# A change to a kernel

A Trainium2 kernel in raw Bass for eight cores. Each change is traced through the code before it is run; then its result is given, and at the end why.

## The inputs

From the reference program:

~~~python
kernel_name = 'mk_prb_d1_jaxref_2048_abe282'
def setup_inputs(seed: int = 0):
    np.random.seed(seed)
    _w = jnp.asarray
    def _L0_attn_setup():
        import jax, jax.numpy as jnp
        import numpy as np
        E, H, KVH, D = (2048, 16, 4, 128)
        HG, R, SYM, VAN = (12, 32, 4, 4)
        BASE = 10000
        EPS = 1e-06
        def _rms_norm(x, w):
            return x * jax.lax.rsqrt(jnp.mean(x * x, axis=-1, keepdims=True) + EPS) * w
        def _rotate_half(x):
            x1, x2 = jnp.split(x, 2, axis=-1)
            return jnp.concatenate([-x2, x1], axis=-1)
        def _rope(q, k):
            S = q.shape[2]
            inv_freq = 1.0 / BASE ** (jnp.arange(0, D, 2, dtype=jnp.float32) / D)
            t = jnp.arange(S, dtype=jnp.float32)
            freqs = jnp.outer(t, inv_freq)
            emb = jnp.concatenate([freqs, freqs], axis=-1)
            cos = jnp.cos(emb)[None, None].astype(q.dtype)
            sin = jnp.sin(emb)[None, None].astype(q.dtype)
            return (q * cos + _rotate_half(q) * sin, k * cos + _rotate_half(k) * sin)
        key = jax.random.key(seed)
        ks = jax.random.split(key, 9)
        B, S = (1, 2048)
        std = 0.02
        return {'x': jax.random.normal(ks[0], (B, S, E), jnp.float32), 'Wq': jax.random.normal(ks[1], (E, E), jnp.float32) * std, 'Wk': jax.random.normal(ks[2], (KVH * D, E), jnp.float32) * std, 'Wv': jax.random.normal(ks[3], (KVH * D, E), jnp.float32) * std, 'Wo': jax.random.normal(ks[4], (E, E), jnp.float32) * std, 'q_norm_w': jnp.ones((D,), jnp.float32), 'k_norm_w': jnp.ones((D,), jnp.float32), 'Wrq': jax.random.normal(ks[5], (HG * R, E), jnp.float32) * 0.01, 'Wrk': jax.random.normal(ks[6], (HG * R, E), jnp.float32) * 0.01, 'graph_scale': jax.random.normal(ks[7], (HG,), jnp.float32) * 0.1}
    _L0_attn_in = _L0_attn_setup()
    def _L0_ffn_setup():
        import jax, jax.numpy as jnp
        import numpy as np
        key = jax.random.key(seed)
        k1, k2, k3, k4, k5 = jax.random.split(key, 5)
        B, L, H, N = (2, 2048, 2048, 8192)
        x = jax.random.normal(k1, (B, L, H), dtype=jnp.float32)
        W0 = jax.random.normal(k2, (N, H), dtype=jnp.float32) * (1.0 / np.sqrt(H))
        bias0 = jax.random.normal(k3, (N,), dtype=jnp.float32) * 0.02
        W1 = jax.random.normal(k4, (H, N), dtype=jnp.float32) * (1.0 / np.sqrt(N))
        bias1 = jax.random.normal(k5, (H,), dtype=jnp.float32) * 0.02
        return {'x': x, 'W0': W0, 'bias0': bias0, 'W1': W1, 'bias1': bias1}
    _L0_ffn_in = _L0_ffn_setup()
    _d = {
        "L0_attn_x": _L0_attn_in["x"],
        "L0_attn_Wq": _L0_attn_in["Wq"],
        "L0_attn_Wk": _L0_attn_in["Wk"],
        "L0_attn_Wv": _L0_attn_in["Wv"],
        "L0_attn_Wo": _L0_attn_in["Wo"],
        "L0_attn_q_norm_w": _L0_attn_in["q_norm_w"],
        "L0_attn_k_norm_w": _L0_attn_in["k_norm_w"],
        "L0_attn_Wrq": _L0_attn_in["Wrq"],
        "L0_attn_Wrk": _L0_attn_in["Wrk"],
        "L0_attn_graph_scale": _L0_attn_in["graph_scale"],
        "L0_ffn_W0": _L0_ffn_in["W0"],
        "L0_ffn_bias0": _L0_ffn_in["bias0"],
        "L0_ffn_W1": _L0_ffn_in["W1"],
        "L0_ffn_bias1": _L0_ffn_in["bias1"],
    }
    _x0 = _d["L0_attn_x"]
    _d["L0_attn_x"] = jax.random.normal(jax.random.fold_in(jax.random.key(seed), 1), (8, 2048, 2048), dtype=_x0.dtype)
    del _x0
    return _d
~~~

## The kernel

This version passes the check below. Parts that the changes do not touch are left out, as marked.

~~~python
import contextlib
import numpy as np
import ml_dtypes
import concourse.bass as bass
import concourse.mybir as mybir
from concourse.bass_utils import run_bass_kernel_spmd
F32 = mybir.dt.float32
BF16 = mybir.dt.bfloat16
AF = mybir.ActivationFunctionType
ALU = mybir.AluOpType
AX = mybir.AxisListType
BFD = ml_dtypes.bfloat16
E = 2048
H = 16
KVH = 4
D = 128
HG = 12
SYM = 4
NEC = 16
WBS = 4
CBS = 8
LAG = 3
O_LAG = 17
INV_SQRT_D = float(1.0 / np.sqrt(np.float32(128.0)))
C_NEGC, C_EPSLN, C_EPSRMS, C_INV_E, C_INV_D, C_HALF, C_ZERO, C_ONE, C_NEGH, C_NEG1 = range(10)
class Use:
    def __init__(self, slot, load, released_by):
        self.slot = slot
        self.load = load
        self.released_by = released_by
def weight_plan(NN):
    load, held, done = [0] * (WBS + 3), [None] * (WBS + 3), {}
    plan = {}
    def use(key, slot):
        load[slot] += 1
        before = held[slot]
        done[key[0]] = done.get(key[0], 0) + 1
        held[slot] = (key[0], done[key[0]])
        plan[key] = Use(slot, 16 * load[slot], before)
# ... lines 40 to 55 left out
def build(S):
    NT = S // 128
    NSC = S // 512
    nc = bass.Bass("TRN2", target_bir_lowering=False)
    d_x = nc.dram_tensor("x", [S, E], F32, kind="ExternalInput").ap()
    d_xT = nc.dram_tensor("xT", [E, S], F32, kind="ExternalInput").ap()
    d_wq = nc.dram_tensor("wq", [H, 128, NEC, 128], F32, kind="ExternalInput").ap()
    d_wk = nc.dram_tensor("wk", [KVH, 128, NEC, 128], F32, kind="ExternalInput").ap()
    d_wv = nc.dram_tensor("wv", [128, 4, 4, 512], F32, kind="ExternalInput").ap()
    d_wrq = nc.dram_tensor("wrq", [3, 128, NEC, 128], F32, kind="ExternalInput").ap()
    d_wrk = nc.dram_tensor("wrk", [3, 128, NEC, 128], F32, kind="ExternalInput").ap()
    d_wo = nc.dram_tensor("wo", [16, 128, NEC, 128], F32, kind="ExternalInput").ap()
    d_w0 = nc.dram_tensor("w0", [64, 128, NEC, 128], F32, kind="ExternalInput").ap()
    d_w1 = nc.dram_tensor("w1", [16, 128, 64, 128], F32, kind="ExternalInput").ap()
    d_qnw = nc.dram_tensor("qnw", [128, 1], F32, kind="ExternalInput").ap()
    d_knw = nc.dram_tensor("knw", [128, 1], F32, kind="ExternalInput").ap()
    d_cos = nc.dram_tensor("costab", [128, S], F32, kind="ExternalInput").ap()
    d_sin = nc.dram_tensor("sintab", [128, S], F32, kind="ExternalInput").ap()
    d_rotm = nc.dram_tensor("rotm", [128, 128], BF16, kind="ExternalInput").ap()
    d_ident = nc.dram_tensor("ident", [128, 128], BF16, kind="ExternalInput").ap()
    d_mask = nc.dram_tensor("maskbuf", [128, 128], BF16, kind="ExternalInput").ap()
    d_gs = nc.dram_tensor("gs2", [128, 3], F32, kind="ExternalInput").ap()
    d_hm = nc.dram_tensor("headmask", [128, 4], F32, kind="ExternalInput").ap()
    d_b0 = nc.dram_tensor("b0r", [128, 64], F32, kind="ExternalInput").ap()
    d_b1 = nc.dram_tensor("b1r", [128, 16], F32, kind="ExternalInput").ap()
    d_cst = nc.dram_tensor("cst", [128, 10], F32, kind="ExternalInput").ap()
    d_onesm = nc.dram_tensor("onesm", [128, 128], BF16, kind="ExternalInput").ap()
    d_y1sp = nc.dram_tensor("y1sp", [E, S], BF16, kind="Internal").ap()
    d_xsp = nc.dram_tensor("xsp", [2, 128, NEC * 512], BF16, kind="Internal").ap()
    d_out = nc.dram_tensor("outT", [E, S], F32, kind="ExternalOutput").ap()
    NN = NSC * H
    KT_O = 0
    V_O = KT_O + 4 * S
    RSQ_O = V_O + NT * 512
    RSK_O = RSQ_O + 3 * S
    QT_O = RSK_O + 3 * S
    AT_O = QT_O + 4 * 512
    P_O = AT_O + 2 * 16 * 512
    WB_O = P_O + 4 * 2048
    TK_O = WB_O + WBS * 2048
    ARENA = 64 * 1024
    XS_O = V_O
    KQSQ_O = P_O
    KRAW_O = P_O + 3 * 512
    KT1_O = P_O + 6 * 512
    KT2_O = P_O + 9 * 512
    KLN_O = P_O + 10 * 512
    KRS_O = P_O + 12 * 512
    plan = weight_plan(NN)
    cx = contextlib.ExitStack()
    EC = cx.enter_context
    xnT = EC(nc.sbuf_tensor("xnT", [128, NEC * S], BF16))
    ar = EC(nc.sbuf_tensor("ar", [128, ARENA], BF16))
    xst = ar[:, XS_O:XS_O + 2 * 4096].bitcast(F32)
    tmp = EC(nc.sbuf_tensor("tmp", [128, 6 * 1024], BF16))
# ... lines 111 to 122 left out
    krs = ar[:, KRS_O:KRS_O + 2048].bitcast(F32)
    klnb = ar[:, KLN_O:KLN_O + 1024].bitcast(F32)
    cstS = EC(nc.sbuf_tensor("cstS", [128, 10], F32))
    qnwS = EC(nc.sbuf_tensor("qnwS", [128, 2], F32))
    knwS = EC(nc.sbuf_tensor("knwS", [128, 1], F32))
    hmS = EC(nc.sbuf_tensor("hmS", [128, 4], F32))
    gsS = EC(nc.sbuf_tensor("gsS", [128, 4], F32))
    b0S = EC(nc.sbuf_tensor("b0S", [128, 64], F32))
    b1S = EC(nc.sbuf_tensor("b1S", [128, 16], F32))
    lnS = EC(nc.sbuf_tensor("lnS", [128, 16], F32))
    rotmS = EC(nc.sbuf_tensor("rotmS", [128, 128], BF16))
    identS = EC(nc.sbuf_tensor("identS", [128, 128], BF16))
    onesmS = EC(nc.sbuf_tensor("onesmS", [128, 128], BF16))
    maskS = EC(nc.sbuf_tensor("maskS", [128, 128], BF16))
    statS = EC(nc.sbuf_tensor("statS", [128, 128], F32))
    scb = [EC(nc.psum_tensor("sc%d" % i, [128, 1024], F32)) for i in range(2)]
    ps = [scb[i // 2][:, i % 2 * 512:(i % 2 + 1) * 512] for i in range(4)]
    ps += [EC(nc.psum_tensor("ps%d" % i, [128, 512], F32))[:, :] for i in range(4, 8)]
    trb = [ps[i].bitcast(BF16) for i in (6, 7)]
    def sem(name):
        return EC(nc.semaphore(name))
# ... lines 144 to 162 left out
    s_gs = sem("gshalf_done")
# ... lines 164 to 173 left out
    s_rev = sem("r_evicted")
    s_vmm = sem("v_matmuls_done")
# ... lines 176 to 182 left out
    s_qt1 = sem("q_cos_product_done")
    s_rot = sem("q_rot_matmul_done")
    s_qt2 = sem("q_sin_product_done")
    s_qT = sem("q_rope_done")
    s_kT = sem("k_rope_done")
    s_z = sem("head_rows_ready")
    s_sc = sem("score_piece_done")
    s_mall = sem("row_max_ready")
    s_max = sem("negated_max_ready")
    s_d = sem("max_step_ready")
    s_exp = sem("exp_done")
    s_w = sem("piece_weights_done")
    s_scl = sem("row_scaled")
# ... lines 196 to 211 left out
    LN_SLOT = {0: 0, 2: 1, 4: 2, 6: 3}
    def xn(ec, t):
        return (t // 512) * NEC * 512 + ec * 512 + t % 512
    def slot_at(slot):
        return WB_O + slot * 2048 if slot < WBS else AT_O + (12288, 8192, 10240)[slot - WBS]
    def tab_at(i):
        return TK_O + i % 2 * 1024
    def pieces(u):
        out = []
        for r in range(2):
            L = 128 * (u // 32 * 4 + u % 2 * 2 + r + 1)
            if L <= 1024:
                out.append((r, 0, L))
            else:
                m = 512 if L <= 1280 else 1024
                out += [(r, 0, m), (r, m, L)]
        return out
    first_piece = [0]
    for u in range(2 * NN):
        first_piece.append(first_piece[-1] + len(pieces(u)))
    def row_len(u, r):
        return 128 * (u // 32 * 4 + u % 2 * 2 + r + 1)
    def p_at(u, r):
        if u < 32:
            return P_O + u % 4 * 1024 + r * 512
        if u < 64:
            return P_O + u % 4 * 2048 + r * 1024
        return u % 4 // 2 * 4096 + r * 2048 + (8192 if u % 2 else P_O)
    def p_in(u):
        return xnT if u >= 64 and u % 2 else ar
    def p_freed(u):
        if u >= 68 or 4 <= u < 32 or 36 <= u < 64:
            return u - 4
        return {32: 29, 33: 31, 64: 61, 66: 63}.get(u)
    def pt_of(v):
        w = row_len(v, 1) * 2 - 128
        if v < 32:
            o = P_O + 4096 + v % 4 * 1024
            return ar[:, o:o + w]
        o = v % 4 * 2048 if v < 64 else v % 2 * 4096
        return xnT[:, o:o + w]
    def pt_freed(v):
        if v >= 64:
            return {64: 62, 65: 64}.get(v, v - 1)
        return v - 3 if v % 32 >= 4 else 0
    def batches(v):
        return (row_len(v, 1) // 128 + 3) // 4
# ... lines 259 to 261 left out
    def by_vector(v, b):
        return v >= 64 and b == 1
    def batch_out(v, b):
        pt = pt_of(v)
        x, y = b * 1024, min(b * 1024 + 1024, row_len(v, 1) * 2 - 128)
        return pt[:, x:y], trb[1][:, 0:y - x]
    def stat(u, i, n=1, step=1):
        o = u % 4 * 32 + i
        return statS[:, o:o + n * step:step]
    def v_bank(tt):
        return ps[tt % 4] if tt < 4 else ps[6]
    def z_at(i):
        return (AT_O + 14336 if i < 16 else WB_O + 6144) + i % 4 * 512
    def z_head(i):
        return i // 16 * H + (i % 16 // 2 if i % 16 < 2 * SYM else i % 16 - SYM)
    def z_first(n):
        return n // H * 16 + (n % H * 2 if n % H < SYM else n % H + SYM)
    def o_bank(o):
        return ps[6] if o < 48 else ps[5 + o % 2]
    def wb(u, i):
        return ar[:, slot_at(u.slot) + i * 128:slot_at(u.slot) + (i + 1) * 128]
    def cring(n):
        return xnT[:, (n + 4) % CBS * 2048:((n + 4) % CBS + 1) * 2048]
    def released(u):
        stage, n = u.released_by
        if stage == "k":
            return s_kr, 30 + n
        if stage == "r":
            return s_kr, 35 + n
        if stage == "v":
            return s_vmm, 16
        return {"q": s_qmm, "o": s_omm}[stage], n
    def xn_half(t, half):
        o = t // 4 * NEC * 512 + half * 8 * 512
        return xnT[:, o:o + 8 * 512].rearrange("p (e t) -> p e t", t=512)[:, :, t % 4 * 128:t % 4 * 128 + 128]
    def ln_at(t):
        return t % 2 * 8
    def ffn_done(n):
        p, r = n // 128, n % 128
        if r < 64:
            return s_w0mm, 2 * (64 * p + r + 1)
        return s_w1blk, 64 * p + r - 63
    def sync_program(e):
        for t in range(NT):
            if t >= 2:
                e.wait_ge(s_norm, t - 1)
            e.dma_start(xst[:, t % 2 * 2048:(t % 2 + 1) * 2048],
                        d_x[t * 128:(t + 1) * 128, :]).then_inc(s_feed[t % 2], 16)
        for half in range(2):
            e.wait_ge(s_xev[half], NT)
        for c in range(2):
            e.dma_start(d_xsp[c, :, :], xnT[:, c * NEC * 512:(c + 1) * NEC * 512]).then_inc(s_xsp, 16)
        def out_tile(n):
            p, eoc, c = n // 32, n % 32 // 2, n % 2
            c += 2 * (1 - p)
            return slice(eoc * 128, (eoc + 1) * 128), slice(c * 512, (c + 1) * 512)
        def store(n):
            r, k = out_tile(n)
            e.wait_ge(s_f2, n + 1)
            e.dma_start(d_out[r, k], fst[:, 512 + n % 2 * 512:1024 + n % 2 * 512]).then_inc(s_out[n % 2], 16)
# ... lines 322 to 340 left out
    def vector_program(e):
        step = 0
        def normalise(t):
# ... lines 344 to 346 left out
            if t >= 2:
                e.wait_ge(s_norm, t - 1)
            e.reduce_sum(lnS[:, a:a + 1], xs, axis=AX.X).then_inc(s_sum, 1)
            e.wait_ge(s_sum, t + 1)
            e.wait_ge(s_sq, t + 1)
            e.tensor_scalar(lnS[:, a + 2:a + 4], lnS[:, a:a + 2], 1.0 / 2048.0, None,
                            ALU.mult).then_inc(s_mom, 1)
            e.wait_ge(s_mom, t + 1)
            e.scalar_tensor_tensor(lnS[:, a + 4:a + 5], lnS[:, a + 2:a + 3], lnS[:, a + 2:a + 3],
                                   lnS[:, a + 3:a + 4], ALU.mult, ALU.subtract).then_inc(s_var, 1)
            e.wait_ge(s_rs, t + 1)
            if t >= 2:
                e.wait_ge(s_xtr, 2 * t - 2)
            e.tensor_scalar(xnr[t % 2], xs, lnS[:, a + 2:a + 3], lnS[:, a + 6:a + 7],
                            ALU.subtract, ALU.mult).then_inc(s_norm, 1)
        def evict_xn(t):
            e.wait_ge(s_xtr, 2 * t + 2)
            e.tensor_copy(xn_half(t, 1), trb[1].rearrange("p (e t) -> p e t", t=128)).then_inc(s_xev[1], 1)
        for t in range(4):
            normalise(t)
            if t:
                evict_xn(t - 1)
        evict_xn(3)
        e.wait_ge(s_const, 160)
        e.tensor_scalar(gsS[:, 3:4], gsS[:, 0:1], 0.5, None, ALU.mult).then_inc(s_gs, 1)
        e.tensor_scalar(qnwS[:, 1:2], qnwS[:, 0:1], INV_SQRT_D, None, ALU.mult).then_inc(s_qw, 1)
        for c in range(NSC):
            for s in range(10):
                if c < NSC - 1 and s in LN_SLOT:
                    normalise(4 * (c + 1) + LN_SLOT[s])
                if c < NSC - 1 and s - 3 in LN_SLOT:
                    evict_xn(4 * (c + 1) + LN_SLOT[s - 3])
                if 2 <= s <= 5:
# ... lines 380 to 387 left out
                    e.scalar_tensor_tensor(ar[:, raw:raw + 512], ps[(10 * c + k) % 4][:, :], knwS[:, 0:1],
                                           krs[:, n % 2 * 512:(n % 2 + 1) * 512],
                                           ALU.mult, ALU.mult).then_inc(s_kraw, 1)
                    e.wait_ge(s_kraw, n + 1)
                    if k == 0:
# ... lines 393 to 395 left out
                    e.tensor_tensor(ar[:, t1:t1 + 512], ar[:, raw:raw + 512],
                                    ar[:, tab_at(c):tab_at(c) + 512], ALU.mult).then_inc(s_kt1, 1)
                if 4 <= s <= 7:
                    k = s - 4
# ... lines 400 to 404 left out
                    e.tensor_tensor(ar[:, KT2_O:KT2_O + 512], ps[5],
                                    ar[:, tab_at(c) + 512:tab_at(c) + 1024],
                                    ALU.mult).then_inc(s_kt2, 1)
                    e.wait_ge(s_kt2, n + 1)
                    e.wait_ge(s_kt1, n + 1)
# ... lines 410 to 412 left out
        def scale_q(n):
            i = 4 + n // 16
            e.wait_ge(s_qrs, n + 1)
            if n:
                e.wait_ge(s_rot, n)
                e.wait_ge(s_qt1, n)
            e.scalar_tensor_tensor(qraw, ps[6], qnwS[:, 1:2], qrs, ALU.mult, ALU.mult).then_inc(s_qraw, 1)
            e.wait_ge(s_qraw, n + 1)
            if n % 16 == 0:
                e.wait_ge(s_tab[i % 2], 32 * (i // 2 + 1))
            if n:
                e.wait_ge(s_qT, n)
            e.tensor_tensor(qt1, qraw, ar[:, tab_at(i):tab_at(i) + 512], ALU.mult).then_inc(s_qt1, 1)
        def rotate_q(n):
            i = 4 + n // 16
            qo = QT_O + n % 4 * 512
            e.wait_ge(s_rot, n + 1)
            if n:
                e.wait_ge(s_qT, n)
            e.tensor_tensor(qt2, ps[5], ar[:, tab_at(i) + 512:tab_at(i) + 1024], ALU.mult).then_inc(s_qt2, 1)
            e.wait_ge(s_qt2, n + 1)
            e.wait_ge(s_qt1, n + 1)
            e.tensor_tensor(ar[:, qo:qo + 512], qt1, qt2, ALU.add).then_inc(s_qT, 1)
        def tiny(ins):
            nonlocal step
            ins.then_inc(s_dve, 1)
            step += 1
            e.wait_ge(s_dve, step)
# ... lines 441 to 453 left out
        def scale_row(u, r):
            L, p, t = row_len(u, r), p_at(u, r), p_in(u)
            m = pieces(u)[2 * r][2] if u >= 64 else L
            if m < L:
                e.tensor_scalar(t[:, p + m:p + L], t[:, p + m:p + L], stat(u, 27 + 2 * r), None, ALU.mult)
            e.tensor_scalar(t[:, p:p + m], t[:, p:p + m], stat(u, 26 + 2 * r), None, ALU.mult).then_inc(s_scl, 1)
        def evict_p(v, b):
            e.wait_ge(s_ptr, first_batch[v] + b + 1)
            if b == 1 and pt_freed(v):
                e.wait_ge(s_av, pt_freed(v))
            to, bank = batch_out(v, b)
            e.tensor_copy(to, bank).then_inc(s_pev, 1)
        e.wait_ge(s_qw, 1)
        scale_q(0)
# ... lines 468 to 470 left out
        for u in range(2 * NN):
# ... lines 472 to 475 left out
            for k, (r, a, b) in enumerate(cut):
                e.wait_ge(s_sc, pc + 1)
                e.tensor_reduce(stat(u, 2 * r + (a > 0)), scb[pc % 2][:, 0:b - a], axis=AX.X, op=ALU.max,
                                negate=True).then_inc(s_max, 1)
# ... lines 480 to 528 left out
    def scalar_program(e):
# ... lines 530 to 539 left out
            e.activation(lnS[:, a + 5:a + 6], lnS[:, a + 4:a + 5], AF.Ln, bias=cstS[:, C_EPSLN:C_EPSLN + 1],
                         scale=cstS[:, C_NEG1:C_NEG1 + 1]).then_inc(s_lnl, 1)
            e.wait_ge(s_lnl, t + 1)
            e.activation(lnS[:, a + 6:a + 7], lnS[:, a + 5:a + 6], AF.Exp,
                         scale=cstS[:, C_NEGH:C_NEGH + 1]).then_inc(s_rs, 1)
        e.dma_start(cstS[:, :], d_cst[:, :]).then_inc(s_cst, 16)
        for dst, csrc in ((qnwS[:, 0:1], d_qnw), (knwS, d_knw), (gsS[:, 0:3], d_gs), (hmS, d_hm), (b0S, d_b0), (b1S, d_b1),
                          (rotmS, d_rotm), (identS, d_ident), (onesmS, d_onesm), (maskS, d_mask)):
            e.dma_start(dst[:, :], csrc[:, :]).then_inc(s_const, 16)
        e.wait_ge(s_cst, 16)
        def evict_xn(t):
            e.wait_ge(s_xtr, 2 * t + 1)
            e.activation(xn_half(t, 0), trb[0].rearrange("p (e t) -> p e t", t=128), AF.Copy).then_inc(s_xev[0], 1)
# ... lines 553 to 556 left out
        evict_xn(3)
        e.wait_ge(s_gs, 1)
        for c in range(NSC):
            for s in range(10):
# ... lines 561 to 580 left out
                        e.wait_ge(s_kraw, n - 1)
                    e.activation(krs[:, n % 2 * 512:(n % 2 + 1) * 512], klnb, AF.Exp,
                                 scale=cstS[:, C_NEGH:C_NEGH + 1]).then_inc(s_krs, 1)
                if s >= 4:
                    i = s - 4
                    e.wait_ge(s_kr, 10 * c + s + 1)
                    if i < 3:
                        ro = RSQ_O + i * S + c * 512
                        e.activation(ar[:, ro:ro + 512], ps[(10 * c + s) % 4][:, :], AF.Copy).then_inc(s_rev, 1)
                    else:
                        ro = RSK_O + (i - 3) * S + c * 512
                        gcol = 3 if i == 3 else i - 3
                        e.activation(ar[:, ro:ro + 512], ps[(10 * c + s) % 4][:, :], AF.Identity,
                                     scale=gsS[:, gcol:gcol + 1]).then_inc(s_rev, 1)
        def evict_v(tt):
            e.wait_ge(s_vmm, tt + 1)
            if tt == 0:
                e.wait_ge(s_norm, NT)
            e.activation(ar[:, V_O + tt * 512:V_O + (tt + 1) * 512], v_bank(tt),
                         AF.Copy).then_inc(s_vev, 1)
        def square_q(n):
            e.wait_ge(s_qmm, n + 1)
            if n:
                e.wait_ge(s_dmm, n)
            else:
                e.wait_ge(s_xtr, 2 * NT)
            e.activation(qsq, ps[6], AF.Square).then_inc(s_qsq, 1)
        def rms_q(n):
            e.wait_ge(s_dmm, n + 1)
            if n:
                e.wait_ge(s_qrs, n)
            e.activation(qln, ps[5], AF.Ln, bias=cstS[:, C_EPSRMS:C_EPSRMS + 1],
                         scale=cstS[:, C_INV_D:C_INV_D + 1]).then_inc(s_qln, 1)
            e.wait_ge(s_qln, n + 1)
            if n:
                e.wait_ge(s_qraw, n)
            e.activation(qrs, qln, AF.Exp, scale=cstS[:, C_NEGH:C_NEGH + 1]).then_inc(s_qrs, 1)
        def evict_av(v):
            sc, h, pr = v // 32, v // 2 % 16, v % 2
            e.wait_ge(s_av, v + 1)
            if sc >= 2 and v % 32 == 0:
                e.wait_ge(s_omm, 16 * (sc - 1))
            ao = AT_O + sc % 2 * 8192 + h * 512 + pr * 256
            e.activation(ar[:, ao:ao + 256], ps[4][:, 0:256], AF.Copy).then_inc(s_aT, 1)
        def evict_y1(o):
            e.wait_ge(s_omm, o + 1)
            if o >= 4:
                e.wait_ge(s_y1st[o % 4], 16 * (o // 4))
            e.activation(y1s[o % 4], o_bank(o), AF.Copy).then_inc(s_y1ev, 1)
        def wait_for_p(u):
            if p_freed(u) is not None:
                e.wait_ge(s_ptr, first_batch[p_freed(u) + 1])
            elif u in (34, 35):
                e.wait_ge(s_av, 30 + 2 * (u - 34))
            elif u == 65:
                e.wait_ge(s_xsp, 32)
                e.wait_ge(s_qmm, 32)
        def evict_p(v, b):
            e.wait_ge(s_ptr, first_batch[v] + b + 1)
            if b == 0 and pt_freed(v):
                e.wait_ge(s_av, pt_freed(v))
            if v == 32 and b == 0:
                e.wait_ge(s_xsp, 32)
                e.wait_ge(s_qmm, 16)
            to, bank = batch_out(v, b)
            e.activation(to, bank, AF.Copy).then_inc(s_pev, 1)
        def gelu(p, j, half):
            if p and j % 16 == 0 and half == 0:
                e.wait_ge(s_w1blk, 64 - 3 + j // 16)
            g = (64 * p + j) * 2 + half
            e.wait_ge(s_w0mm, g + 1)
            e.activation(ar[:, j * 1024 + half * 512:j * 1024 + (half + 1) * 512], ps[g % 4],
                         AF.Gelu, bias=b0S[:, j:j + 1]).then_inc(s_gelu, 1)
        square_q(0)
        evict_v(0)
# ... lines 656 to 694 left out
        for b in range(4):
            if not by_vector(2 * NN - 1, b):
                evict_p(2 * NN - 1, b)
            gelu(0, b // 2, b % 2)
        evict_av(2 * NN - 2)
        evict_av(2 * NN - 1)
        for o in range(48, 64):
            evict_y1(o)
        for p in range(2):
            for j in range(2 * (1 - p), 64):
                for half in range(2):
                    gelu(p, j, half)
    def tensor_program(e):
        e.wait_ge(s_const, 160)
        def bank_free(G):
            if G < 4:
                return
            c, s = (G - 4) // 10, (G - 4) % 10
            if G - 4 >= 40:
                e.wait_ge(s_vev, G - 43)
            elif s < 4:
                e.wait_ge(s_kraw, 4 * c + s + 1)
            else:
                e.wait_ge(s_rev, 6 * c + s - 3)
        def transpose_xn(t):
            e.wait_ge(s_norm, t + 1)
            for half in range(2):
                if t:
                    e.wait_ge(s_xev[half], t)
                for i in range(8):
                    ec = half * 8 + i
                    mm = e.transpose(trb[half][:, i * 128:(i + 1) * 128], xnr[t % 2][:, ec * 128:(ec + 1) * 128],
                                     identS[:, :])
                mm.then_inc(s_xtr, 1)
        for t in range(4):
            transpose_xn(t)
        for c in range(NSC):
            for half in range(2):
                e.wait_ge(s_xev[half], 4 * (c + 1))
            for s in range(10):
                G = 10 * c + s
# ... lines 736 to 741 left out
                for ec in range(NEC):
                    mm = e.matmul(ps[G % 4][:, :], ar[:, wo + ec * 128:wo + (ec + 1) * 128],
                                  xnT[:, xn(ec, c * 512):xn(ec, c * 512) + 512],
                                  start=(ec == 0), stop=(ec == NEC - 1))
                mm.then_inc(s_kr, 1)
                if 2 <= s <= 5:
                    n = 4 * c + s - 2
# ... lines 749 to 764 left out
        def value(tt):
# ... lines 766 to 769 left out
            if tt == 0:
                for i in range(4):
                    e.wait_ge(s_wload[i], plan[("v", i)].load)
            for ec in range(NEC):
                vo = WB_O + ec // 4 * 2048 + ec % 4 * 512
                mm = e.matmul(v_bank(tt), xnT[:, xn(ec, tt * 128):xn(ec, tt * 128) + 128],
                              ar[:, vo:vo + 512], start=(ec == 0), stop=(ec == NEC - 1))
            mm.then_inc(s_vmm, 1)
        def query(n, lo=0, hi=NEC):
            u, sc = plan[("q", n)], n // 16
            if lo == 0:
                e.wait_ge(s_wload[u.slot], u.load)
                if n:
                    e.wait_ge(s_qraw, n)
# ... lines 784 to 790 left out
            if hi == NEC:
                mm.then_inc(s_qmm, 1)
        def sum_q(n):
            e.wait_ge(s_qsq, n + 1)
            if n:
                e.wait_ge(s_qt2, n)
            else:
                e.wait_ge(s_kt2, 16)
            e.matmul(ps[5], onesmS[:, :], qsq, start=True, stop=True).then_inc(s_dmm, 1)
        def rot_q(n):
            e.wait_ge(s_qraw, n + 1)
            e.wait_ge(s_qln, n + 1)
            e.matmul(ps[5], rotmS[:, :], qraw, start=True, stop=True).then_inc(s_rot, 1)
        def output(o, lo=0, hi=NEC):
            u, sc = plan[("o", o)], o // 16
            if lo == 0:
                e.wait_ge(s_wload[u.slot], u.load)
                if o >= 48:
                    e.wait_ge(s_y1ev, o - 1)
                elif o:
                    e.wait_ge(s_y1ev, o)
                e.wait_ge(s_qraw, min(o + O_LAG + 3, NN))
                e.wait_ge(s_aT, 32 * (sc + 1))
            for ec in range(lo, hi):
                ao = AT_O + sc % 2 * 8192 + ec * 512
                mm = e.matmul(o_bank(o), wb(u, ec), ar[:, ao:ao + 512], start=(ec == 0), stop=(ec == NEC - 1))
            if hi == NEC:
                mm.then_inc(s_omm, 1)
        def scores(u, r, a, b, pc):
            n, sc, h = u // 2, u // 32, u // 2 % 16
            g, c = h // 4, h // 4
            last = b == row_len(u, r)
            so = (u % 2 * 2 + r) * 128
            qo = QT_O + n % 4 * 512 + so
            if pc >= 2:
                e.wait_ge(s_exp, pc - 1)
            if h < HG and a == 0 and r == 0 and u % 2 == 0:
                e.wait_ge(s_z, z_first(n + 1))
            for x in range(a, b, 512):
                y = min(x + 512, b)
                bank = scb[pc % 2][:, x - a:y - a]
                diag = last and y == b
                mm = e.matmul(bank, ar[:, qo:qo + 128], ar[:, KT_O + g * S + x:KT_O + g * S + y],
                              start=True, stop=(h >= HG and not diag))
                if diag:
                    mm = e.matmul(scb[pc % 2][:, y - a - 128:y - a], identS[:, :], maskS[:, :],
                                  start=False, stop=(h >= HG))
                if h < HG:
                    z = z_at(z_first(n)) + so
                    mm = e.matmul(bank, ar[:, z:z + 128], ar[:, RSK_O + c * S + x:RSK_O + c * S + y],
                                  start=False, stop=(h >= SYM))
                if h < SYM:
                    z = z_at(z_first(n) + 1) + so
                    mm = e.matmul(bank, ar[:, z:z + 128], ar[:, RSQ_O + c * S + x:RSQ_O + c * S + y],
                                  start=False, stop=True)
            mm.then_inc(s_sc, 1)
        def attend(v, part, parts):
            g, nt = v // 2 % 16 // 4, row_len(v, 1) // 128
            lo, hi = nt * part // parts, nt * (part + 1) // parts
            if part == 0:
                e.wait_ge(s_pev, first_batch[v + 1])
                if v:
                    e.wait_ge(s_aT, v)
            for tt in range(lo, hi):
                x = 0 if tt < nt - 1 else 128
                mm = e.matmul(ps[4][:, x:256], ar[:, V_O + tt * 512 + g * 128:V_O + tt * 512 + (g + 1) * 128],
                              pt_of(v)[:, tt * 256:(tt + 1) * 256 - x], start=(tt == 0), stop=(tt == nt - 1))
            if part == parts - 1:
                mm.then_inc(s_av, 1)
        def transpose_p(v, b):
            nt, B = row_len(v, 1) // 128, first_batch[v] + b
# ... lines 862 to 866 left out
            for tt in range(4 * b, min(4 * b + 4, nt)):
                for r in range(2):
                    if r == 1 or tt < nt - 1:
                        p = p_at(v, r) + tt * 128
                        mm = e.transpose(trb[1][:, o:o + 128], p_in(v)[:, p:p + 128], identS[:, :])
                        o += 128
            mm.then_inc(s_ptr, 1)
        def expand(p, j, halves=(0, 1)):
            w = 128 * p + j
            e.wait_ge(s_cload[w % CBS], 16 * (w // CBS + 1))
            for half in halves:
                g = (64 * p + j) * 2 + half
                if g >= 4:
                    e.wait_ge(s_gelu, g - 3)
                for ec in range(NEC):
                    mm = e.matmul(ps[g % 4], cring(w)[:, ec * 128:(ec + 1) * 128],
                                  xnT[:, xn(ec, (2 + half) * 512):xn(ec, (2 + half) * 512) + 512],
                                  start=(ec == 0), stop=(ec == NEC - 1))
                mm.then_inc(s_w0mm, 1)
        query(0)
        value(0)
# ... lines 888 to 895 left out
        e.wait_ge(s_kT, 16)
        e.wait_ge(s_rev, 24)
        pc = 0
        for u in range(2 * NN):
# ... lines 900 to 928 left out
        e.wait_ge(s_exp, pc)
        for b in range(4):
            transpose_p(2 * NN - 1, b)
            expand(0, b // 2, (b % 2,))
        attend(2 * NN - 2, 0, 1)
        attend(2 * NN - 1, 0, 1)
        for o in range(48, 64):
            output(o)
        for p in range(2):
            if p:
                e.wait_ge(s_xre, 32)
            for j in range(2 * (1 - p), 64):
                expand(p, j)
            if p == 0:
                e.wait_ge(s_y1ev, 64)
            for eoc in range(16):
                n = 32 * p + 2 * eoc
                for q in range(4):
                    w = 128 * p + 64 + eoc * 4 + q
                    e.wait_ge(s_cload[w % CBS], 16 * (w // CBS + 1))
                    if eoc == 0:
                        e.wait_ge(s_gelu, 128 * p + 32 * (q + 1))
                    if q == 0 and n >= 4:
                        e.wait_ge(s_f1, n - 2)
                    for half in range(2):
# ... lines 954 to 958 left out
                        if q == 3 and half == 0:
                            mm.then_inc(s_w1mm, 1)
                    mm.then_inc(s_w1blk, 1)
    def gpsimd_program(e):
        uses = list(plan)
        def load(k):
            if k >= len(uses):
                return
            key = uses[k]
            u = plan[key]
            if key[0] == "v":
                src = d_wv[:, key[1], :, :]
            elif key[0] == "k":
                src = d_wk[key[1], :, :, :]
            else:
                src = {"q": d_wq, "o": d_wo}[key[0]][key[1] % 16, :, :, :]
            if u.released_by:
                free, value = released(u)
                e.wait_ge(free, value)
            e.dma_start(ar[:, slot_at(u.slot):slot_at(u.slot) + 2048], src).then_inc(s_wload[u.slot], 16)
        def ffn_load(n):
            r = n % 128
            src = d_w0[r, :, :, :] if r < 64 else d_w1[(r - 64) // 4, :, r % 4 * 16:(r % 4 + 1) * 16, :]
            if n >= CBS:
                free, value = ffn_done(n - CBS)
                e.wait_ge(free, value)
            e.dma_start(cring(n), src).then_inc(s_cload[n % CBS], 16)
        def tables(i):
            c, to = i % 4, tab_at(i)
            for src in (d_cos, d_sin):
                e.dma_start(ar[:, to:to + 512], src[:, c * 512:(c + 1) * 512]).then_inc(s_tab[i % 2], 16)
                to += 512
        def store_y1(o):
            e.wait_ge(s_y1ev, o + 1)
            e.dma_start(d_y1sp[o % 16 * 128:(o % 16 + 1) * 128, o // 16 * 512:(o // 16 + 1) * 512],
                        y1s[o % 4]).then_inc(s_y1st[o % 4], 16)
        def x_here(t):
            e.wait_ge(s_feed[t % 2], 16 * (t // 2 + 1))
# ... lines 997 to 1001 left out
        for i in range(6):
            x_here((3, 4, 4, 5, 5, 6)[i])
            src = d_wrq[i, :, :, :] if i < 3 else d_wrk[i - 3, :, :, :]
            e.dma_start(ar[:, AT_O + i * 2048:AT_O + (i + 1) * 2048], src).then_inc(s_rload[i], 16)
        tables(1)
        load(8)
        for i in range(2, 5):
            e.wait_ge(s_kT, 4 * (i - 1))
            tables(i)
        for k in range(4, 8):
            load(k)
        load(9)
        load(10)
        e.wait_ge(s_kT, 16)
        tables(5)
        def head_rows(n):
            c, j, i = n % H // 4, n % H % 4, z_first(n)
            for x, ro in enumerate((RSQ_O, RSK_O) if n % H < SYM else (RSQ_O,)):
                if i + x >= 4:
                    e.wait_ge(s_sc, first_piece[2 * z_head(i + x - 4) + 2])
                if i + x == 16:
                    e.wait_ge(s_vmm, NT)
                o = ro + c * S + n // H * 512
                z = z_at(i + x)
                e.tensor_scalar(ar[:, z:z + 512], ar[:, o:o + 512], hmS[:, j:j + 1], None,
                                ALU.mult).then_inc(s_z, 1)
        e.wait_ge(s_rev, 24)
        head_rows(0)
        load(11)
        k = 12
        for n in range(NN):
            if n + 1 < NN and (n + 1) % H < HG:
                head_rows(n + 1)
            if n in (18, 34):
                e.wait_ge(s_qT, n - 2)
                tables(6 + n // 34)
            if n < 12:
                load(k)
                k += 1
            if n == 12:
                for i in range(3):
                    load(k)
                    k += 1
            if H <= n + 2 < NN:
                load(k)
                k += 1
            if n >= O_LAG:
                load(k)
                k += 1
            if n > O_LAG:
                store_y1(n - O_LAG - 1)
        for n in range(CBS):
            if n in (0, 2):
                e.wait_ge(s_ptr, first_batch[126 + n])
            if n in (4, 6):
                e.wait_ge(s_av, 127 + (n - 4) // 2)
            ffn_load(n)
            if n == 1:
                load(k)
                k += 1
                store_y1(46)
        store_y1(47)
        for o in range(48, 64):
            load(k)
            k += 1
            store_y1(o)
        for n in range(CBS, 256):
            ffn_load(n)
    with cx:
        block = EC(nc.Block())
        block.sync(sync_program)
        block.vector(vector_program)
        block.scalar(scalar_program)
# ... lines 1075 to 1077 left out
def _colblocks(WT, nb):
    K, N = WT.shape
    assert N == nb * 128
    return np.ascontiguousarray(WT.reshape(K // 128, 128, nb, 128).transpose(2, 1, 0, 3))
def _host_inputs(S, L0_attn_Wq, L0_attn_Wk, L0_attn_Wv, L0_attn_Wo,
                 L0_attn_q_norm_w, L0_attn_k_norm_w, L0_attn_Wrq, L0_attn_Wrk,
                 L0_attn_graph_scale, L0_ffn_W0, L0_ffn_bias0, L0_ffn_W1,
                 L0_ffn_bias1):
    f32 = np.float32
    base = {}
    base["wq"] = _colblocks(np.ascontiguousarray(L0_attn_Wq.T), 16)
    base["wk"] = _colblocks(np.ascontiguousarray(L0_attn_Wk.T), 4)
    base["wv"] = np.ascontiguousarray(
        np.ascontiguousarray(L0_attn_Wv.T).reshape(4, 4, 128, 512).transpose(2, 0, 1, 3))
    base["wrq"] = _colblocks(np.ascontiguousarray(L0_attn_Wrq.T), 3)
    base["wrk"] = _colblocks(np.ascontiguousarray(L0_attn_Wrk.T), 3)
    base["wo"] = _colblocks(np.ascontiguousarray(L0_attn_Wo.T), 16)
    base["w0"] = _colblocks(np.ascontiguousarray(L0_ffn_W0.T), 64)
    base["w1"] = _colblocks(np.ascontiguousarray(L0_ffn_W1.T), 16)
    qw = np.asarray(L0_attn_q_norm_w, f32)
    kw = np.asarray(L0_attn_k_norm_w, f32)
    base["qnw"] = np.ascontiguousarray(qw.reshape(128, 1))
    base["knw"] = np.ascontiguousarray(kw.reshape(128, 1))
    expnt = np.arange(0, 128, 2, dtype=f32) / f32(128.0)
    invf = (f32(1.0) / np.power(f32(10000.0), expnt)).astype(f32)
    t = np.arange(S, dtype=f32)
    freqs = np.outer(t, invf).astype(f32)
    emb = np.concatenate([freqs, freqs], axis=1)
    base["costab"] = np.ascontiguousarray(np.cos(emb).T.astype(f32))
    base["sintab"] = np.ascontiguousarray(np.sin(emb).T.astype(f32))
    rotm = np.zeros((128, 128), np.float32)
    for d in range(64):
        rotm[d + 64, d] = -1.0
        rotm[d, d + 64] = 1.0
    base["rotm"] = rotm.astype(BFD)
    base["ident"] = np.eye(128, dtype=BFD)
    mp = np.arange(128)[:, None]
    mm_ = np.arange(128)[None, :]
    base["maskbuf"] = np.where(mm_ <= mp, 0.0, -1e30).astype(BFD)
    gs = np.asarray(L0_attn_graph_scale, f32)
    gs2 = np.zeros((128, 3), f32)
    for c in range(3):
        gs2[:, c] = gs[4 * c + np.arange(128) // 32]
    base["gs2"] = gs2
    base["headmask"] = (np.arange(128)[:, None] // 32 == np.arange(4)[None, :]).astype(f32)
    base["b0r"] = np.ascontiguousarray(np.asarray(L0_ffn_bias0, f32).reshape(64, 128).T)
    base["b1r"] = np.ascontiguousarray(np.asarray(L0_ffn_bias1, f32).reshape(16, 128).T)
    cst = np.zeros((128, 10), f32)
    cst[:, 1] = 1e-5
    cst[:, 2] = 1e-6
# ... lines 1128 to 1137 left out
def kernel(L0_attn_x, L0_attn_Wq, L0_attn_Wk, L0_attn_Wv, L0_attn_Wo,
           L0_attn_q_norm_w, L0_attn_k_norm_w, L0_attn_Wrq, L0_attn_Wrk,
           L0_attn_graph_scale, L0_ffn_W0, L0_ffn_bias0, L0_ffn_W1, L0_ffn_bias1):
    S = L0_attn_x.shape[1]
    base = _host_inputs(S, L0_attn_Wq, L0_attn_Wk, L0_attn_Wv, L0_attn_Wo,
                        L0_attn_q_norm_w, L0_attn_k_norm_w, L0_attn_Wrq,
                        L0_attn_Wrk, L0_attn_graph_scale, L0_ffn_W0,
                        L0_ffn_bias0, L0_ffn_W1, L0_ffn_bias1)
    nc = build(S)
    B = L0_attn_x.shape[0]
# ... lines 1148 to 1158 left out
~~~

## The check

Each version is built for the chip and then run in the instruction-level simulator with its race detector on. The run must end, and the outputs must be finite and agree with the reference within bounds. A version can fail by a data race, a semaphore race, a deadlock, NaN or inf, wrong values, a read of memory that it has not written, or a refusal by the build. The simulator fills memory that was never written with NaN and refuses most reads of bytes that still belong to an earlier tile.

## Change 1, to the kernel above

~~~diff
--- before.py
+++ after.py
@@ -74,7 +74,7 @@
     d_rotm = nc.dram_tensor("rotm", [128, 128], BF16, kind="ExternalInput").ap()
     d_ident = nc.dram_tensor("ident", [128, 128], BF16, kind="ExternalInput").ap()
     d_mask = nc.dram_tensor("maskbuf", [128, 128], BF16, kind="ExternalInput").ap()
-    d_gs = nc.dram_tensor("gs2", [128, 3], F32, kind="ExternalInput").ap()
+    d_gs = nc.dram_tensor("gs2", [128, 4], F32, kind="ExternalInput").ap()
     d_hm = nc.dram_tensor("headmask", [128, 4], F32, kind="ExternalInput").ap()
     d_b0 = nc.dram_tensor("b0r", [128, 64], F32, kind="ExternalInput").ap()
     d_b1 = nc.dram_tensor("b1r", [128, 16], F32, kind="ExternalInput").ap()
@@ -126,7 +126,7 @@
     qnwS = EC(nc.sbuf_tensor("qnwS", [128, 2], F32))
     knwS = EC(nc.sbuf_tensor("knwS", [128, 1], F32))
     hmS = EC(nc.sbuf_tensor("hmS", [128, 4], F32))
-    gsS = EC(nc.sbuf_tensor("gsS", [128, 4], F32))
+    gsS = EC(nc.sbuf_tensor("gsS", [128, 6], F32))
     b0S = EC(nc.sbuf_tensor("b0S", [128, 64], F32))
     b1S = EC(nc.sbuf_tensor("b1S", [128, 16], F32))
     lnS = EC(nc.sbuf_tensor("lnS", [128, 16], F32))
@@ -186,6 +186,8 @@
     s_qT = sem("q_rope_done")
     s_kT = sem("k_rope_done")
     s_z = sem("head_rows_ready")
+    s_zm = sem("pair_rows_cleared")
+    s_zd = [sem("even_pair_rows_copied"), sem("odd_pair_rows_copied")]
     s_sc = sem("score_piece_done")
     s_mall = sem("row_max_ready")
     s_max = sem("negated_max_ready")
@@ -270,12 +272,18 @@
         return statS[:, o:o + n * step:step]
     def v_bank(tt):
         return ps[tt % 4] if tt < 4 else ps[6]
-    def z_at(i):
-        return (AT_O + 14336 if i < 16 else WB_O + 6144) + i % 4 * 512
-    def z_head(i):
-        return i // 16 * H + (i % 16 // 2 if i % 16 < 2 * SYM else i % 16 - SYM)
-    def z_first(n):
-        return n // H * 16 + (n % H * 2 if n % H < SYM else n % H + SYM)
+    def z_at(n):
+        h = n % H
+        return (AT_O + 14336 if n < H else WB_O + 6144) + (h % 2 + (0 if h < SYM else 2)) * 512
+    def z_before(n):
+        h = n % H
+        if h % HG >= 2 and h not in (4, 5):
+            return n - 2
+        return n - H + (2 if h < SYM else 6) if n >= 2 * H else None
+    def rk_at(h):
+        if h < SYM:
+            return RSQ_O if h < 2 else RSK_O
+        return RSK_O + h // 4 * S
     def o_bank(o):
         return ps[6] if o < 48 else ps[5 + o % 2]
     def wb(u, i):
@@ -311,6 +319,17 @@
             e.wait_ge(s_xev[half], NT)
         for c in range(2):
             e.dma_start(d_xsp[c, :, :], xnT[:, c * NEC * 512:(c + 1) * NEC * 512]).then_inc(s_xsp, 16)
+        e.wait_ge(s_rev, 24)
+        for n in range(NN):
+            h = n % H
+            if h < SYM:
+                e.wait_ge(s_zm, 2 if n < H else 4)
+                if z_before(n) is not None:
+                    e.wait_ge(s_sc, first_piece[2 * z_before(n) + 2])
+                a, o = h % 2 * 64, rk_at(h) + n // H * 512
+                for to, at in ((a, a + 32), (a + 32, a)):
+                    e.dma_start(ar[to:to + 32, z_at(n):z_at(n) + 512],
+                                ar[at:at + 32, o:o + 512]).then_inc(s_zd[h % 2], 16)
         def out_tile(n):
             p, eoc, c = n // 32, n % 32 // 2, n % 2
             c += 2 * (1 - p)
@@ -368,7 +387,7 @@
                 evict_xn(t - 1)
         evict_xn(3)
         e.wait_ge(s_const, 160)
-        e.tensor_scalar(gsS[:, 3:4], gsS[:, 0:1], 0.5, None, ALU.mult).then_inc(s_gs, 1)
+        e.tensor_scalar(gsS[:, 4:6], gsS[:, 0:4:3], 0.5, None, ALU.mult).then_inc(s_gs, 1)
         e.tensor_scalar(qnwS[:, 1:2], qnwS[:, 0:1], INV_SQRT_D, None, ALU.mult).then_inc(s_qw, 1)
         for c in range(NSC):
             for s in range(10):
@@ -543,7 +562,7 @@
             e.activation(lnS[:, a + 6:a + 7], lnS[:, a + 5:a + 6], AF.Exp,
                          scale=cstS[:, C_NEGH:C_NEGH + 1]).then_inc(s_rs, 1)
         e.dma_start(cstS[:, :], d_cst[:, :]).then_inc(s_cst, 16)
-        for dst, csrc in ((qnwS[:, 0:1], d_qnw), (knwS, d_knw), (gsS[:, 0:3], d_gs), (hmS, d_hm), (b0S, d_b0), (b1S, d_b1),
+        for dst, csrc in ((qnwS[:, 0:1], d_qnw), (knwS, d_knw), (gsS[:, 0:4], d_gs), (hmS, d_hm), (b0S, d_b0), (b1S, d_b1),
                           (rotmS, d_rotm), (identS, d_ident), (onesmS, d_onesm), (maskS, d_mask)):
             e.dma_start(dst[:, :], csrc[:, :]).then_inc(s_const, 16)
         e.wait_ge(s_cst, 16)
@@ -584,12 +603,11 @@
                 if s >= 4:
                     i = s - 4
                     e.wait_ge(s_kr, 10 * c + s + 1)
-                    if i < 3:
-                        ro = RSQ_O + i * S + c * 512
+                    ro = (RSQ_O if i < 3 else RSK_O) + i % 3 * S + c * 512
+                    if i in (1, 2):
                         e.activation(ar[:, ro:ro + 512], ps[(10 * c + s) % 4][:, :], AF.Copy).then_inc(s_rev, 1)
                     else:
-                        ro = RSK_O + (i - 3) * S + c * 512
-                        gcol = 3 if i == 3 else i - 3
+                        gcol = {0: 4, 3: 5}.get(i, i - 3)
                         e.activation(ar[:, ro:ro + 512], ps[(10 * c + s) % 4][:, :], AF.Identity,
                                      scale=gsS[:, gcol:gcol + 1]).then_inc(s_rev, 1)
         def evict_v(tt):
@@ -698,10 +716,15 @@
             gelu(0, b // 2, b % 2)
         evict_av(2 * NN - 2)
         evict_av(2 * NN - 1)
+        j = 2
         for o in range(48, 64):
             evict_y1(o)
+            for _ in range(1 + o % 2):
+                for half in range(2):
+                    gelu(0, j, half)
+                j += 1
         for p in range(2):
-            for j in range(2 * (1 - p), 64):
+            for j in range(26 * (1 - p), 64):
                 for half in range(2):
                     gelu(p, j, half)
     def tensor_program(e):
@@ -818,14 +841,17 @@
                 mm.then_inc(s_omm, 1)
         def scores(u, r, a, b, pc):
             n, sc, h = u // 2, u // 32, u // 2 % 16
-            g, c = h // 4, h // 4
+            g = h // 4
             last = b == row_len(u, r)
             so = (u % 2 * 2 + r) * 128
             qo = QT_O + n % 4 * 512 + so
             if pc >= 2:
                 e.wait_ge(s_exp, pc - 1)
             if h < HG and a == 0 and r == 0 and u % 2 == 0:
-                e.wait_ge(s_z, z_first(n + 1))
+                if h < SYM:
+                    e.wait_ge(s_zd[h % 2], 32 * (sc * 2 + h // 2 + 1))
+                else:
+                    e.wait_ge(s_z, sc * (HG - SYM) + h - SYM + 1)
             for x in range(a, b, 512):
                 y = min(x + 512, b)
                 bank = scb[pc % 2][:, x - a:y - a]
@@ -836,12 +862,8 @@
                     mm = e.matmul(scb[pc % 2][:, y - a - 128:y - a], identS[:, :], maskS[:, :],
                                   start=False, stop=(h >= HG))
                 if h < HG:
-                    z = z_at(z_first(n)) + so
-                    mm = e.matmul(bank, ar[:, z:z + 128], ar[:, RSK_O + c * S + x:RSK_O + c * S + y],
-                                  start=False, stop=(h >= SYM))
-                if h < SYM:
-                    z = z_at(z_first(n) + 1) + so
-                    mm = e.matmul(bank, ar[:, z:z + 128], ar[:, RSQ_O + c * S + x:RSQ_O + c * S + y],
+                    z = z_at(n) + so
+                    mm = e.matmul(bank, ar[:, z:z + 128], ar[:, rk_at(h) + x:rk_at(h) + y],
                                   start=False, stop=True)
             mm.then_inc(s_sc, 1)
         def attend(v, part, parts):
@@ -932,12 +954,16 @@
             expand(0, b // 2, (b % 2,))
         attend(2 * NN - 2, 0, 1)
         attend(2 * NN - 1, 0, 1)
+        j = 2
         for o in range(48, 64):
             output(o)
+            for _ in range(1 + o % 2):
+                expand(0, j)
+                j += 1
         for p in range(2):
             if p:
                 e.wait_ge(s_xre, 32)
-            for j in range(2 * (1 - p), 64):
+            for j in range(26 * (1 - p), 64):
                 expand(p, j)
             if p == 0:
                 e.wait_ge(s_y1ev, 64)
@@ -1014,23 +1040,26 @@
         load(10)
         e.wait_ge(s_kT, 16)
         tables(5)
+        def clear_pairs(n):
+            for j in range(2):
+                rows = slice(64 * (1 - j), 64 * (1 - j) + 64)
+                e.memset(ar[rows, z_at(n + j):z_at(n + j) + 512], 0.0).then_inc(s_zm, 1)
         def head_rows(n):
-            c, j, i = n % H // 4, n % H % 4, z_first(n)
-            for x, ro in enumerate((RSQ_O, RSK_O) if n % H < SYM else (RSQ_O,)):
-                if i + x >= 4:
-                    e.wait_ge(s_sc, first_piece[2 * z_head(i + x - 4) + 2])
-                if i + x == 16:
-                    e.wait_ge(s_vmm, NT)
-                o = ro + c * S + n // H * 512
-                z = z_at(i + x)
-                e.tensor_scalar(ar[:, z:z + 512], ar[:, o:o + 512], hmS[:, j:j + 1], None,
-                                ALU.mult).then_inc(s_z, 1)
+            h = n % H
+            if z_before(n) is not None:
+                e.wait_ge(s_sc, first_piece[2 * z_before(n) + 2])
+            o = RSQ_O + h // 4 * S + n // H * 512
+            e.tensor_scalar(ar[:, z_at(n):z_at(n) + 512], ar[:, o:o + 512], hmS[:, h % 4:h % 4 + 1], None,
+                            ALU.mult).then_inc(s_z, 1)
+        clear_pairs(0)
+        load(11)
         e.wait_ge(s_rev, 24)
-        head_rows(0)
-        load(11)
         k = 12
         for n in range(NN):
-            if n + 1 < NN and (n + 1) % H < HG:
+            if n == 13:
+                e.wait_ge(s_vmm, NT)
+                clear_pairs(H)
+            if SYM <= (n + 1) % H < HG:
                 head_rows(n + 1)
             if n in (18, 34):
                 e.wait_ge(s_qT, n - 2)
@@ -1057,15 +1086,20 @@
                 e.wait_ge(s_av, 127 + (n - 4) // 2)
             ffn_load(n)
             if n == 1:
+                store_y1(46)
                 load(k)
                 k += 1
-                store_y1(46)
-        store_y1(47)
+        ffn, used = CBS, 2
         for o in range(48, 64):
             load(k)
             k += 1
-            store_y1(o)
-        for n in range(CBS, 256):
+            while ffn < CBS + used:
+                ffn_load(ffn)
+                ffn += 1
+            store_y1(o - 1)
+            used += 1 + o % 2
+        store_y1(63)
+        for n in range(ffn, 256):
             ffn_load(n)
     with cx:
         block = EC(nc.Block())
@@ -1089,8 +1123,12 @@
     base["wk"] = _colblocks(np.ascontiguousarray(L0_attn_Wk.T), 4)
     base["wv"] = np.ascontiguousarray(
         np.ascontiguousarray(L0_attn_Wv.T).reshape(4, 4, 128, 512).transpose(2, 0, 1, 3))
-    base["wrq"] = _colblocks(np.ascontiguousarray(L0_attn_Wrq.T), 3)
-    base["wrk"] = _colblocks(np.ascontiguousarray(L0_attn_Wrk.T), 3)
+    wrq, wrk = np.array(L0_attn_Wrq.T), np.array(L0_attn_Wrk.T)
+    pairs = np.stack([wrk[:, :128].reshape(E, SYM, 32), wrq[:, :128].reshape(E, SYM, 32)], axis=2)
+    wrq[:, :128] = pairs[:, :2].reshape(E, 128)
+    wrk[:, :128] = pairs[:, 2:].reshape(E, 128)
+    base["wrq"] = _colblocks(wrq, 3)
+    base["wrk"] = _colblocks(wrk, 3)
     base["wo"] = _colblocks(np.ascontiguousarray(L0_attn_Wo.T), 16)
     base["w0"] = _colblocks(np.ascontiguousarray(L0_ffn_W0.T), 64)
     base["w1"] = _colblocks(np.ascontiguousarray(L0_ffn_W1.T), 16)
@@ -1115,9 +1153,13 @@
     mm_ = np.arange(128)[None, :]
     base["maskbuf"] = np.where(mm_ <= mp, 0.0, -1e30).astype(BFD)
     gs = np.asarray(L0_attn_graph_scale, f32)
-    gs2 = np.zeros((128, 3), f32)
-    for c in range(3):
+    gs2 = np.zeros((128, 4), f32)
+    for c in (1, 2):
         gs2[:, c] = gs[4 * c + np.arange(128) // 32]
+    pair = np.arange(128) // 64
+    rk = np.arange(128) // 32 % 2 == 0
+    gs2[:, 0] = np.where(rk, gs[pair], 2.0)
+    gs2[:, 3] = np.where(rk, gs[2 + pair], 2.0)
     base["gs2"] = gs2
     base["headmask"] = (np.arange(128)[:, None] // 32 == np.arange(4)[None, :]).astype(f32)
     base["b0r"] = np.ascontiguousarray(np.asarray(L0_ffn_bias0, f32).reshape(64, 128).T)
~~~

### Trace

1. The diff, in order.
 - `d_gs` becomes [128,4]; `gsS` becomes [128,6].
 - New semaphores: `s_zm` and two `s_zd`.
 - `z_at` is reindexed by head; `z_before` and `rk_at` are new; `z_head` and `z_first` are gone.
 - Sync: after the `d_xsp` stores it waits `s_rev` 24, then issues two SBUF-to-SBUF DMAs for each head under SYM.
 - Vector: `gsS[:, 4:6]` from `gsS[:, 0:4:3]`.
 - Scalar: the constant load is 4 wide; r evictions use scale columns 4, 1, 2 and 5; 24 gelu tiles move between the last outputs.
 - Tensor: scores use one head matmul instead of two for h<4; expands interleave with outputs 48..63.
 - Gpsimd: memsets clear pair slots, `head_rows` covers h 4..11 only, FFN loads interleave.
 - Host: wrq/wrk block 0 is re-paired; gs2 columns 0 and 3 are new.

2. Host pairing. `pairs` has shape (E, 4, 2, 32): for each head, rk then rq. `pairs[:, :2]` gives rk0 rq0 rk1 rq1 and goes to wrq block 0; heads 2 and 3 go to wrk block 0. `np.stack` copies before the writes, so nothing aliases. RSQ chunk 0 therefore holds partitions 0-31 rk0, 32-63 rq0, 64-95 rk1, 96-127 rq1. Head h%2 starts at a = 64*(h%2). The DMAs place rq in z rows a..a+31 and rk in a+32..a+63. The matmul gives rq(s)·rk(t) + rk(s)·rq(t), the symmetric form, on rows scaled as follows.

3. Scaling. Columns 4 and 5 are half of columns 0 and 3: rk rows get gs/2, rq rows get 1. Both tables hold rk·gs/2 and rq·1, and z copies those scaled rows. Product: (rq)(rk gs/2) + (rk gs/2)(rq). Before, z held masked rq against RSK (gs/2 times rk) and masked RSK against RSQ: the same sum. Column 0: gs[pair] is heads 0, 1; column 3: gs[2+pair] is heads 2, 3. `gcol`: i=0 gives 4, i=3 gives 5, i=4 gives 1, i=5 gives 2; i=1, 2 copy. `ro`: i=3 gives RSK_O. Correct. `wrk` chunks 1, 2 are unchanged.

4. Vector operand `gsS[:, 0:4:3]` picks columns 0 and 3, two elements, matching 4:6. The scalar engine waits `s_gs` 1 before use. The gs DMA width [128,4] matches `d_gs`. The count on `s_const` is still ten DMAs, 160. Legal.

5. Slots. For n<16 the base is AT_O+14336, four slots of 512, ending at AT_O+16384, the AT buffer end. Heads 0, 2 use slot 0; 1, 3 slot 1; even h≥4 slot 2, odd slot 3. For n≥16 the base is WB_O+6144, that is WB slot 3. The AT region for sc=1 is AT_O+8192+h*512, so h 12..15 of sc 1 write those slots: `evict_av` at v=56 and above, after sc-0 scores. Before, the same range held the z rows for i<16, with the same lifetime.

6. Is AT_O+14336 free at `clear_pairs(0)`? The r weights use AT_O to AT_O+12288, and `slot_at` extra slots are AT_O+12288 (to 14336), 8192 and 10240. None reaches 14336. The memset formerly had no equivalent before `s_rev` 24. Other arena names (KT and so on) sit below AT_O or from P_O up. The left-out lines 111 to 122 might place more; `k` loads use those slot indexes only. So the memset is closed on printed lines.

7. Memset rows: j=0 clears 64..127 of slot 0, j=1 clears 0..63 of slot 1. Even heads fill 0..63 of slot 0, odd 64..127 of slot 1. Slots are complete. DMA partitions and memset rows are disjoint. Start partitions 0 and 64 are legal quadrants. Sync waits `s_zm` 2, both memsets; for n≥16, 4. Good.

8. Who orders the second clear? At gpsimd n==13, `s_vmm` 16 is waited, then slot 3 of WB is cleared. Could WB slot 3 be a load target? value reads `WB_O + ec//4*2048`, slot 3 included, for all 16 tt; after `s_vmm` 16 that is done. Formerly z rows for i≥16 had that same wait. No later load into slot 3 was possible then. `load(k)` order at n≤12 is unaffected; the plan is unchanged, so slot 3 stays z space. The DMA that loaded it completed before the values ran (`s_wload` waited).

9. z reuse, `z_before`. h%12≥2 and h not 4, 5: h=2, 3 and 6..11 give n-2, the same slot. h=14, 15 are never used; h=12, 13 neither. h=0, 1, 4, 5 give, for n≥32, n-16+2 (h=2, 3) or n-16+6 (h=10, 11), the last prior user of the slot. For n in 16..31 the base is new: None. The wait value is `first_piece[2m+2]`, all pieces of head m. Correct. n=48 gives 34, again right.

10. The zeroed halves persist: only rows a..a+63 are rewritten. sc=1, 2, 3 share the WB base. Slots 0 and 1 zeros are kept. Tensor waiting only on `s_zd` implies sync waited `s_zm`; the DMA issue follows that, so the clears are ordered before.

11. `s_zd` counting: two DMAs per head, 32 per head on the parity semaphore. The wait is 32*(sc*2 + h//2 + 1). Can increments of the next same-parity head meet the wait early? Head n+2's DMAs are issued after `s_sc` for n (z_before n-2), scored after that wait. For h=0, 1 at sc=1 (n=16): z_before is None, so DMAs for n=16 could issue while n=2's are in flight?

12. Sync's order: n=2 waits scores of n=0; n=3 waits scores of n=1; then n=16 waits `s_zm` 4, from gpsimd at n==13 after `head_rows`. Before that, gpsimd issued `head_rows(11)` at n=10, which waited scores of n=9, which follow on the tensor queue the wait for n=2 and n=3. So both were waited. n=32 waits scores of 18, n=33 of 19, both after their own waits. Ordered, one head in flight per parity.

13. `s_z`: 8 per sc; the wait is sc*8 + h-4+1. `head_rows` is called for (n+1)%16 in 4..11, in order. Good. Previously `head_rows(0)` waited `s_rev` 24 first; that wait still stands before the loop. Partition starts are full. RSQ chunk h//4 is 1 or 2, `rk_at` is RSK_O + h//4*S, right.

14. Deadlock question: sync blocks in the n loop up to n=51, before `out_tile` work. What does sync do after? Stores and, in left-out lines 322-340, presumably xre loads, needed at FFN time. n=51 waits scores of 49, before the FFN stage. Does anything need sync earlier? x feed and xsp precede. Gpsimd at n==13 waits `s_vmm` 16: produced by tensor values, whose position is partly left out; formerly the wait came at `i+x==16`, i.e. `head_rows(16)` called at n=15. Now it comes at n=13, ahead of `load(k)` for n=13 and `head_rows` none (14, 15 no rows). Loads resume at n=14, under `H <= n + 2`. Do the values need anything from gpsimd later? They need load("v") weights, earlier. `evict_v`, tt==0 waits norm. `s_vmm` depends on tensor progress up to whichever u holds the last value; attends need V early (attend of v=0 needs tt 0..1), while sc 0 needs only V tiles 0..3, so later values may run spread over sc 0, lines 900-928 being unseen.

15. Test it: at n=13, gpsimd has issued `load` once for each n<12 and three at n==12. With k starting at 12, loads 12..26 are issued by then. The plan uses 4 k, 4 v, then q 0..; indexes 8..11 include early q, so q up to about 18 is loaded when released. If the 16th value runs before query 18 is needed, no cycle exists. The release "v" means some use waits `s_vmm` 16 already: `released` returns `s_vmm, 16` for a load taking a v slot, so the unseen plan has that load among the following ones. Three loads at n==12 suggest exactly the v slots freed there; then the wait was already met at n=12. The plan itself is partly left out, so this cannot be settled further; nothing printed makes a cycle.

16. `load(11)` moves before `s_rev` 24: its own release wait still guards it. Its wait is on "q" (`s_qmm`), which query(0), ahead of scores, meets without gpsimd help beyond earlier loads. Scores of n=0 no longer need gpsimd past the clear.

17. SBUF DMA source reads `ar[at:at+32, o:o+512]` of RSQ/RSK after `s_rev` 24: all 6*4 evictions done. Does anything overwrite it? No printed writer. The DMA is bf16 on both sides, no cast, plain HWDGE: legal. Each row is 1024 bytes.

18. FFN tail. Tensor: for o=48..63, 1 + o%2 expands: 24 total, j 2..25. The remainder starts at 26, and scalar matches. PSUM: expand uses ps[g%4] = scb banks; `o_bank(o≥48)` is ps[5], ps[6]; disjoint. g waits `s_gelu` g-3; scalar order is evict_y1(o) then the gelus; tensor order is output(o) then the expands. output(o) waits `s_y1ev` o-1. No cycle.

19. Gelu writes `ar` at j*1024+half*512: j up to 25 reaches 26624. Which live buffers lie there? S=2048: KT 0..8192, V_O 8192..16384, RSQ 16384..22528, RSK 22528..28672, QT 28672..30720, AT 30720..47104. j≤25 ends inside RSK: dead after scores, attends 126 and 127 are issued before and `evict_av` of both precedes on scalar (`s_av` 128), covering KT and V. RSQ/RSK reads are scores, done by `s_exp`. Gpsimd's and sync's reads of RSQ/RSK: their z writes were waited by tensor. QT begins at 28672 = j 28, and AT, read by outputs, at j=30. Not reached.

20. The cring reads xnT: slot (n+4)%8*2048 covers columns 0..16383; expands read xnT columns 16384 on. Loads CBS.. wait `ffn_done(n-8)`. Gpsimd at o=48: used=2, so ffn 8, 9 loaded, needing `s_w0mm` 2 and 4, i.e. expands 0 and 1: done early. At o=49 used=3: ffn 10 waits expand 2, issued after output(48). At o=50 used=5: ffn 11, 12 wait expands 3, 4 (after output 49). So the trip's `load(k)` precedes the wait, and expand after o-1 needs output(o-1), loaded. The n==1 load is one output weight, so loads lead the outputs; the last trip's used=24 before o=63: ffn up to 31 waits expand 23, after output 62. Holds.

21. store_y1(o-1) at o waits `s_y1ev` o; at o=48 that is store 47, formerly just after the loop. evict_y1(o) waits `s_y1st[o%4]` 16*(o//4), store of o-4; gpsimd's store(o-4) is issued at trip o-3. At trip o-3, ffn loads need expands after output(o-4). No cycle. Swapping store 46 ahead of the load waits `s_y1ev` 47, which needs output 46, whose weight was loaded at n=63 or before. At that point output 46's weight is load n=63 (o = 63-17 = 46), issued; output 47's is the one after. Fine.

22. Weighing: pairing, scaling, slot reuse, parity semaphores and the FFN interleave all close. The riskiest access is the new DMA into z slots; it closes by `e.wait_ge(s_sc, first_piece[2 * z_before(n) + 2])` with `s_zm`. The remaining doubt is the earlier `s_vmm` wait against unseen lines. The forecast is a pass.

Verdict before the run: it passes the check (chance of passing: 80 in 100).

### Result

The version passed the check. It also gave the right result on a Trainium2 chip.

## Why change 1 passed

A near version failed with a semaphore race:

~~~text
SemaphoreRace: PE (I-9639) waits for semaphore $167 pair_rows_copied >= 32, which can be met by SP (I-82) (incremented it to 16), SP (I-83) (incremented it to 32) and also by SP (I-85) (incremented it to 48), SP (I-86) (incremented it to 64): on hardware the wait may pass after either.
~~~

From that version to this one:

~~~diff
--- before.py
+++ after.py
@@ -188,5 +188,5 @@
     s_z = sem("head_rows_ready")
     s_zm = sem("pair_rows_cleared")
-    s_zd = sem("pair_rows_copied")
+    s_zd = [sem("even_pair_rows_copied"), sem("odd_pair_rows_copied")]
     s_sc = sem("score_piece_done")
     s_mall = sem("row_max_ready")
@@ -330,5 +330,5 @@
                 for to, at in ((a, a + 32), (a + 32, a)):
                     e.dma_start(ar[to:to + 32, z_at(n):z_at(n) + 512],
-                                ar[at:at + 32, o:o + 512]).then_inc(s_zd, 16)
+                                ar[at:at + 32, o:o + 512]).then_inc(s_zd[h % 2], 16)
         def out_tile(n):
             p, eoc, c = n // 32, n % 32 // 2, n % 2
@@ -850,5 +850,5 @@
             if h < HG and a == 0 and r == 0 and u % 2 == 0:
                 if h < SYM:
-                    e.wait_ge(s_zd, 32 * (sc * SYM + h + 1))
+                    e.wait_ge(s_zd[h % 2], 32 * (sc * 2 + h // 2 + 1))
                 else:
                     e.wait_ge(s_z, sc * (HG - SYM) + h - SYM + 1)
@@ -1080,7 +1080,4 @@
             if n > O_LAG:
                 store_y1(n - O_LAG - 1)
-        for i in range(2):
-            load(k)
-            k += 1
         for n in range(CBS):
             if n in (0, 2):
@@ -1095,7 +1092,6 @@
         ffn, used = CBS, 2
         for o in range(48, 64):
-            if o + 2 < 64:
-                load(k)
-                k += 1
+            load(k)
+            k += 1
             while ffn < CBS + used:
                 ffn_load(ffn)
~~~

The weakest place is the new completion count for the pair rows. Heads 0 and 1 use slots 0 and 1 and have no `z_before`, so sync issues all four of their copies with no wait on scores between the heads.

On the single semaphore of the near version, tensor's wait for 32 is meant for head 0. The message says SP (I-82), (I-83) and also (I-85), (I-86) can meet it. Counts of 16 to 64 are the first four increments that sync issues, so these are the copies of heads 0 and 1. The Trainium skill states the same rule: DMAs in flight on one semaphore can fill a count before the earlier one has landed, so each in-flight slot needs its own.

Here `then_inc(s_zd[h % 2], 16)` separates the neighbours. Within one parity, `e.wait_ge(s_sc, first_piece[2 * z_before(n) + 2])` holds head 2's copies until head 0 is scored, hence past its wait for 32. The two copies of one head still share a semaphore, but the wait takes their full 32. At n = 16 no `z_before` exists. There `s_zm` 4 follows `head_rows(11)`, which waits for head 9's scores, queued after the waits for heads 2 and 3. Heads 32 and 33 wait for the scores of 18 and 19.

The simulator pass and the chip's right result are given separately.

The trace in hindsight. Steps 11 and 12 decided it: they asked whether a later head's increments could meet the wait, and closed n = 2, 3, 16, 17, 32 and 33 with printed waits. Steps 2, 3 and 7 close the values and slot contents.

Two side remarks are false. Step 14 speaks of a `load(k)` for n=13, but no load condition in the loop holds at n = 13; the next load is at n = 14. Step 17 says "No printed writer" for RSQ and RSK, but `gelu` writes over both later; step 19 finds this and shows that the reads come first. Neither changes the verdict.

Steps 8, 15, 16, 20 and 21 rested partly on the left-out plan. In step 21, "output 46's weight is load n=63" and "output 47's is the one after" are unproved: the printed counts give 12 + 12 + 3 + 48 + 47 = 122 loads by the end of the loop. With one use each for 4 k, 4 v and 64 q weights, that likely leaves 50 output weights issued. The result settles step 15's doubt: the earlier `s_vmm` wait did not hang this run.

To carry over. When a change adds DMAs for several slots, check that the increments of each later DMA on a semaphore are ordered after the wait for the earlier count, or after the increments which that wait counts, including at the first use of a new base where no release is waited; elsewhere, following the scores that release the slot shows this.
